# A change to a kernel

A Trainium2 kernel in raw Bass. Each change is traced through the code before it is run; then its result is given, and at the end why.

## The inputs

From the reference program:

~~~python
kernel_name = 'mk_decoder_preln_d1_seqx_r4_3a53ca'
~~~

The reference program's inputs, by name, type and shape:

~~~text
x: float32 [2, 1024, 256]
ctx_1024: float32 [2, 154, 256]
mask_BxS2_ik1: int32 [2, 154]
mask_1xSxS2_ik1: int32 [1, 1024, 154]
L0_attn_ln1_w: float32 [256]
L0_attn_ln1_b: float32 [256]
L0_attn_ln2_w: float32 [256]
L0_attn_ln2_b: float32 [256]
L0_attn_in_proj_w: float32 [1160, 256]
L0_attn_conv_w: float32 [640, 4]
L0_attn_conv_b: float32 [640]
L0_attn_dt_bias: float32 [8]
L0_attn_A_log: float32 [8]
L0_attn_D_param: float32 [8]
L0_attn_norm_w: float32 [512]
L0_attn_out_proj_w: float32 [256, 512]
L0_attn_fc_w: float32 [1024, 256]
L0_attn_fc_b: float32 [1024]
L0_attn_proj_w: float32 [256, 1024]
L0_attn_proj_b: float32 [256]
L0_xattn_Wq: float32 [256, 256]
L0_xattn_bq: float32 [256]
L0_xattn_Wk: float32 [256, 256]
L0_xattn_bk: float32 [256]
L0_xattn_Wv: float32 [256, 256]
L0_xattn_bv: float32 [256]
L0_xattn_Wo: float32 [256, 256]
L0_xattn_bo: float32 [256]
L0_ffn_Wg: float32 [256, 12]
L0_ffn_Wup: float32 [12, 256, 1024]
L0_ffn_bup: float32 [12, 1024]
L0_ffn_Wdown: float32 [12, 1024, 256]
L0_ffn_bdown: float32 [12, 256]
~~~

## The kernel

This version passes the check below. Parts that the changes do not touch are left out, as marked.

~~~python
TW = 128
def build(nc, t):
    import concourse.bass as bass
    from concourse import mybir
    from concourse.alu_op_type import AluOpType as ALU
    from contextlib import ExitStack, contextmanager
    F32, U32, I32 = mybir.dt.float32, mybir.dt.uint32, mybir.dt.int32
    ACT = mybir.ActivationFunctionType
    AX = mybir.AxisListType.X
    ds = bass.ds
    P = 128
    B, L, D = t["x"].shape
    NT = B * L // P
    TG = 4
    NG = NT // TG
    GPB = NG // B
    GW = TG * P
    KB = D // P
    DI = t["out_proj"].shape[0]
    IB = DI // P
    NH = 8
    HD = DI // NH
    NS = 64
    TAPS = 4
    XB = IB + 2
# ... lines 26 to 29 left out
    KT = S2 // 2
# ... lines 31 to 39 left out
    with ExitStack() as ctx:
# ... lines 41 to 44 left out
        ps = ctx.enter_context(nc.psum_tensor("ps", [P, 8, 512], F32))
# ... lines 46 to 48 left out
        ident, upto, after, ones = (consts[:, i, :] for i in range(4))
# ... lines 50 to 56 left out
        EP = t["in_proj"].shape[1]
        win = r1[:, 0:KB * EP].rearrange("p (k e) -> p k e", k=KB)
        wout = r1[:, KB * EP:KB * EP + IB * D].rearrange("p (k d) -> p k d", k=IB)
# ... lines 60 to 74 left out
        CO = {"ln1w": 0, "ln1b": 2, "ln2w": 4, "ln2b": 6, "fcb": 8, "bq": 16, "bk": 18, "normw": 20,
              "convw": 24, "convb": 24 + XB * TAPS}
        RO = {"dtb": 0, "alog": 8, "dpar": 16, "projb": 16 + DI, "bo": 16 + DI + D, "bv": 16 + DI + 2 * D, "tri": 16 + DI + 3 * D,
              "tstart": 16 + DI + 3 * D + E * E}
# ... lines 79 to 90 left out
        nT = sb("nT", [P, KB, GW])
        reg = sb("reg", [P, XB * (GW + 3) + XB * GW + TG * DI])
        o1 = XB * (GW + 3)
        o2 = o1 + XB * GW
        pre = reg[:, 0:o1].rearrange("p (k n) -> p k n", k=XB)
        xbc = reg[:, o1:o2].rearrange("p (k n) -> p k n", k=XB)
        zs = reg[:, o2:o2 + TG * DI].rearrange("p (k n) -> p k n", k=TG)
        gT = reg[:, 0:FB * GW].rearrange("p (k n) -> p k n", k=FB)
        SCR = 11136
        scr = sb("scr", [P, SCR])
# ... lines 101 to 105 left out
        xs = [cut(DI) for _ in range(2)]
        xdt = [cut(DI) for _ in range(2)]
        xw = [cut(DI) for _ in range(2)]
        xsD = [cut(DI) for _ in range(2)]
        bst = [cut(NS) for _ in range(2)]
        gm = [cut(P) for _ in range(2)]
        wgt = [cut(NH * P).rearrange("p (h n) -> p h n", h=NH) for _ in range(2)]
        aU = [cut(NH * P).rearrange("p (h n) -> p h n", h=NH) for _ in range(2)]
        state = cut(DI)
        sdec = cut(DI)
        y1 = cut(DI)
        ygat = [cut(DI) for _ in range(2)]
        at[0] = 0
        qT = cut(KB * GW).rearrange("p (k n) -> p k n", k=KB)
# ... lines 120 to 124 left out
        yT = sb("yT", [P, IB, P])
        sq = sb("sq", [P, DI])
        mk = sb("mk", [P, S2])
        small = {n: sb("s_" + n, [P, TG, NH]) for n in
                 ("raw", "abs", "e", "w", "lw", "wm", "eq", "den", "q", "dt", "a")}
        aneg = sb("aneg", [P, NH])
        cexp = sb("cexp", [P, 3, TG, NH])
# ... lines 132 to 158 left out
        run = cut(E)
        cnt = cut(E)
        cwork = cut(E * max(E, NTOK // TW))
        tabf = cut(2 * E + 1)
        tab = cut(2 * E + 1).bitcast(I32)
        tabc = cut(E).bitcast(I32)
        tilef = cut(MT)
        tiletab = cut(MT).bitcast(I32)
        tstep = cut(E)
        tcmp = cut(MT * E).rearrange("p (k e) -> p k e", k=MT)
        tk = cut(MT)
        xt = cut(SUB * RW).rearrange("p (j n) -> p j n", j=SUB)
        xT = cut(KB * TW).rearrange("p (k n) -> p k n", k=KB)
        meta = cut(SUB * (1 + E)).rearrange("p (j n) -> p j n", j=SUB)
        ysc = cut(SUB * D).rearrange("p (j n) -> p j n", j=SUB)
        ytok = cut(SUB).bitcast(U32)
        eT = gT[:, :, 0:TW]
        x_in, prm_in, mlp_in, att_in = (sem(n) for n in ("x_in", "prm_in", "mlp_in", "att_in"))
        exp_in = [sem(f"exp_in{s}") for s in range(2)]
        acc_in, rows_out, pad_out, xt_in, acc_out = (sem(n) for n in ("acc_in", "rows_out", "pad_out", "xt_in", "acc_out"))
        dve_step = sem("dve_step")
        dve_pad, pool_pad, act_pad, pe_pad, sp_pad = (sem(n) for n in ("dve_pad", "pool_pad", "act_pad", "pe_pad", "sp_pad"))
        dve_names = ("ln_var n_ready nT_ready dt_abs dt_w a_ready conv_done xdt_ready gm_ready w_ready y1_ready "
                     "state_ready yg_ready rms_var h_done wout_ready "
                     "b_var b_n b_nT b_res "
                     "k_flat v_flat kv_ready c_var c_n c_nT c_q c_sc cx_ready c_out c_max "
                     "d_var d_n d_nT d_lg d_shift sel_ready pos_taken pos_ready cw_ready cnt_ready tab_ready xT_ready meta_ready y_sum y_ready aneg_in").split()
        pe_names = ("nT_ps dt_ps x_ps z_ps c_ps xT_ps bg_ps seg_ps off_ps st_ps y_ps yT_ps op_ps "
                    "b_nT_ps b_up_ps b_dn_ps k_ps v_ps c_nT_ps q_ps sc_ps pT_ps val_ps ctx_ps cxT_ps co_ps "
# ... lines 188 to 194 stand in the diff
        def heads(ap):
            return ap.rearrange("p (h n) -> p h n", h=NH)
        def over(ap, n):
            return ap.unsqueeze(2).to_broadcast([ap.shape[0], ap.shape[1], n])
        @contextmanager
        def batch_groups(eng):
            with eng.Fori(0, B) as b:
                with eng.Fori(0, GPB) as gi:
                    yield b, gi, eng.snap(b * GPB + gi)
        def pad_experts(eng, first):
            eng.wait_ge(S["cnt_ready"], 1 + 1)
            with eng.Fori(first, first + E // 2) as e:
                used = eng.value_load(tabc[0:1, ds(e, 1)], min_val=0, max_val=NTOK)
                for r in range(SUB):
                    eng.dma_start(slots[ds(e * ROWS + used + r * P, P), :], padrow).then_inc(pad_out, 16)
        def tap(k, w):
            pp = P if k < IB else NS
            return colv[0:pp, CO["convw"] + k * TAPS + w:CO["convw"] + k * TAPS + w + 1]
        def load_expert(eng, e, s):
            for dst, src in ((wup[s], t["Wup"].rearrange("e (k p) f -> e p k f", p=P)),
                             (wdn[s], t["Wdown"].rearrange("e (k p) d -> e p k d", p=P)),
                             (bup[s][:, :], t["bup"])):
                eng.dma_start(dst, src[ds(e, 1)].squeeze(0)).then_inc(exp_in[s], 16)
            eng.dma_start(bdn[s][:, :], t["bdown"][ds(e, 1)].squeeze(0).partition_broadcast(P)).then_inc(exp_in[s], 16)
        block = ctx.enter_context(nc.Block())
        @block.sync
        def _(sp):
            xv = t["x"].rearrange("b (t p) d -> p (b t) d", p=P)
            sp.dma_start(X[:, :, :], xv).then_inc(x_in, 16)
            prm = [(consts[:, :, :], t["consts"].rearrange("c p n -> p c n")),
                   (headmask[:, :], t["headmask"]), (iota12[:, :], t["iota12"]), (tokid[:, :], t["tokid"]),
                   (colv[:, :], t["cols"]), (rowv[:, :], t["rows"].partition_broadcast(P)),
                   (win, t["in_proj"].rearrange("(k p) e -> p k e", p=P)),
# ... lines 228 to 253 left out
            def read_tile(k):
# ... lines 255 to 257 left out
                sp.sem_inc(sp_pad, 1)
                sp.dma_start(xt, slots[ds(at_row, TW), :].rearrange("(r p) n -> p r n", p=P)).then_inc(xt_in, 16)
            def feed(e, s, another):
# ... lines 261 to 263 left out
                if another:
                    sp.wait_ge(S["dn_ps"], first * SUB + 1)
                    sp.sem_inc(sp_pad, 1)
# ... lines 267 to 276 left out
        def _(dve):
            n = [0]
            def c(ins):
                n[0] += 1
                ins.then_inc(dve_step, 1)
            def f():
                dve.wait_ge(dve_step, n[0])
# ... lines 284 to 288 left out
            TT, TS, STT = dve.tensor_tensor, dve.tensor_scalar, dve.scalar_tensor_tensor
            def moments(a, m, st=st, mean=mean, var=var):
# ... lines 291 to 296 left out
                c(STT(var[:, s], lb[:, s], 0.25, lb[:, s], ALU.mult, ALU.mult))
# ... lines 298 to 300 left out
            for name in dve_names:
                dve.sem_inc(S[name], 1)
# ... lines 303 to 319 left out
                    c(dve.bn_stats(st[:, ds(i, 1), :].squeeze(1), HR[:, ds(i, 1), :].squeeze(1)))
                restart()
            moments(0, NT).then_inc(S["ln_var"], 1)
            dve.wait_ge(prm_in, 8 * 16)
            TS(aneg[:, :], rowv[:, RO["alog"]:RO["alog"] + NH], 80.0, None, ALU.min).then_inc(S["aneg_in"], 1)
            dve.wait_ge(S["aneg_exp"], 1 + 1)
            c(TS(aneg[:, :], aneg[:, :], -1.0, None, ALU.mult))
            for k in range(IB):
                ins = TS(wout[:, k, :], wout[:, k, :], col("normw", k), None, ALU.mult)
                c(ins) if k < IB - 1 else ins.then_inc(S["wout_ready"], 1)
            dve.wait_ge(S["ln_std"], 2 + 1)
            c(dve.reciprocal(rstd[:, :], std[:, :]))
            restart()
            sm = {k: v[:, :, :] for k, v in small.items()}
            with dve.Fori(0, B) as b:
                dve.memset(state[0:NS, :], 0.0).then_inc(S["state_ready"], 1)
                dve.memset(pre[:, :, 0:TAPS - 1], 0.0).then_inc(dve_step, 1)
                dve.wait_ge(dve_step, 1)
                dve.sem_clear(dve_step)
                with dve.Fori(0, GPB) as gi:
                    g = dve.snap(b * GPB + gi)
                    dve.wait_ge(S["nT_ps"], KB * g + 1)
                    dve.wait_ge(S["h_done"], TG * g + 1)
                    dve.sem_inc(dve_pad, 1)
                    for j in range(TG):
                        i = TG * g + j
                        ins = TS(nrm[:, j, :], HR[:, ds(i, 1), :].squeeze(1), mean[:, ds(i, 1)], rstd[:, ds(i, 1)],
                                 ALU.subtract, ALU.mult)
                        c(ins) if j < TG - 1 else ins.then_inc(S["n_ready"], 1)
# ... lines 349 to 359 stand in the diff
                    c(TS(sm["wm"], sm["w"], -1.0, None, ALU.add))
                    f()
                    c(TS(sm["eq"], sm["wm"], 0.0, None, ALU.is_equal))
                    f()
                    c(TT(sm["den"], sm["wm"], sm["eq"], ALU.add))
                    f()
                    c(dve.reciprocal(sm["q"], sm["den"]))
                    f()
# ... lines 368 to 373 stand in the diff
                    c(TT(sm["q"], sm["q"], sm["eq"], ALU.add))
                    f()
                    c(STT(sm["dt"], sm["raw"], 0.0, sm["q"], ALU.max, ALU.add))
                    f()
# ... lines 378 to 395 stand in the diff
                        s = j % 2
                        i = TG * g + j
                        dve.wait_ge(S["xs_ready"], i + 1 + 1)
                        TT(heads(xdt[s]), heads(xs[s]), over(small["dt"][:, j, :], HD), ALU.mult).then_inc(S["xdt_ready"], 1)
                        dve.wait_ge(S["bg_ps"], i + 1 + 1)
                        c(dve.tensor_copy(bst[s], ps[:, 5, 0:NS]))
                        TT(gm[s], ps[:, 5, P:2 * P], upto, ALU.mult).then_inc(S["gm_ready"], 1)
                    def main(j):
                        s = j % 2
                        i = TG * g + j
                        dve.wait_ge(S["gm_ready"], i + 1 + 1)
                        dve.wait_ge(S["e_ready"], i + 1 + 1)
                        TT(wgt[s], wgt[s], gm[s].unsqueeze(1).to_broadcast([P, NH, P]), ALU.mult).then_inc(S["w_ready"], 1)
                        dve.wait_ge(S["off_ps"], i + 1 + 1)
                        dve.wait_ge(S["yg_ready"], i + 1)
                        TT(heads(y1), heads(bank(7)), over(cexp[:, 0, j, :], HD), ALU.mult).then_inc(S["y1_ready"], 1)
                        dve.wait_ge(S["sdec_ready"], i + 1 + 1)
                        dve.wait_ge(S["st_ps"], i + 1 + 1)
                        TT(state[0:NS, :], sdec[0:NS, :], ps[0:NS, 0, :], ALU.add).then_inc(S["state_ready"], 1)
                        dve.wait_ge(S["xsD_ready"], i + 1 + 1)
                        dve.wait_ge(S["y1_ready"], i + 1 + 1)
                        c(TT(y1, y1, xsD[s], ALU.add))
                        f()
# ... lines 419 to 424 stand in the diff
                    before(0)
                    for j in range(TG):
                        if j + 1 < TG:
                            before(j + 1)
                        main(j)
                    dve.wait_ge(S["ss_ready"], TG * g + TG + 1)
                    TS(sv[:, :], ss[:, :], 1.0 / DI, EPS, ALU.mult, ALU.add).then_inc(S["rms_var"], 1)
                    dve.wait_ge(S["rms_std"], g + 1 + 1)
                    c(dve.reciprocal(srs[:, :], sstd[:, :]))
                    f()
                    for j in range(TG):
                        i = TG * g + j
                        dve.wait_ge(S["op_ready"], i + 1 + 1)
                        hr = HR[:, ds(i, 1), :].squeeze(1)
                        STT(hr, nrm[:, j, :], srs[:, j:j + 1], hr, ALU.mult, ALU.add).then_inc(S["h_done"], 1)
                    restart()
            def mlp_norm(g):
                for j in range(TG):
                    c(dve.bn_stats(gst[:, j, :], HR[:, ds(TG * g + j, 1), :].squeeze(1)))
                f()
                moments(0, TG, gst, gmean, gvar).then_inc(S["b_var"], 1)
                dve.wait_ge(S["b_std"], g + 1 + 1)
                c(dve.reciprocal(grstd, gstd))
                f()
                dve.wait_ge(S["b_nT_ps"], KB * g + 1)
                for j in range(TG):
                    ins = TS(nrm[:, j, :], HR[:, ds(TG * g + j, 1), :].squeeze(1), gmean[:, j:j + 1], grstd[:, j:j + 1],
                             ALU.subtract, ALU.mult)
                    c(ins) if j < TG - 1 else ins.then_inc(S["b_n"], 1)
            def mlp_turned(g):
                for k in range(KB):
                    dve.wait_ge(S["b_nT_ps"], KB * g + k + 1 + 1)
                    TS(nT[:, k, :], bank(k), col("ln2w", k), col("ln2b", k), ALU.mult, ALU.add).then_inc(S["b_nT"], 1)
# ... lines 458 to 464 left out
            def block_stats(g):
                dve.wait_ge(S["b_x"], TG * g + TG + 1)
                dve.sem_inc(dve_pad, 1)
# ... lines 468 to 495 left out
            for k in range(KB):
                for b in range(B):
                    c(TT(kbd[:, k, b, :].rearrange("p (h s) -> p h s", h=8),
                         kTs[k][:, b * S2:(b + 1) * S2].unsqueeze(1).to_broadcast([P, 8, S2]),
# ... lines 500 to 518 left out
            def gate_rows(gg):
                dve.wait_ge(S["d_std"], gg + 1 + 1)
                dve.wait_ge(S["rows_gone"], gg + 1)
                dve.sem_inc(dve_pad, 1)
# ... lines 523 to 527 left out
            def gate_turned(gg, k):
                dve.wait_ge(S["d_nT_ps"], KB * gg + k + 1 + 1)
                dve.sem_inc(dve_pad, 1)
                dve.tensor_copy(nT[:, k, :], bank(0)).then_inc(S["d_nT"], 1)
            def gate_top(gg):
                dve.wait_ge(S["lg_ps"], gg + 1 + 1)
                dve.sem_inc(dve_pad, 1)
                dve.tensor_copy(lg, ps[:, 0, 0:TG * E].rearrange("p (j e) -> p j e", j=TG)).then_inc(S["d_lg"], 1)
                dve.wait_ge(S["d_lg"], gg + 1 + 1)
                dve.sem_inc(dve_pad, 1)
# ... lines 538 to 542 left out
                TT(tsh, top[:, :, 0:3], top[:, :, 0:1].to_broadcast([P, TG, 3]), ALU.subtract).then_inc(S["d_shift"], 1)
                f()
                c(dve.tensor_copy(tixf, tix))
            def gate_select(gg):
                f()
                c(TT(oh, iota12[:, :].unsqueeze(1).unsqueeze(1).to_broadcast([P, TG, 3, E]),
                     tixf[:, :, 0:3].unsqueeze(3).to_broadcast([P, TG, 3, E]), ALU.is_equal))
# ... lines 550 to 562 left out
            def gate_weights(gg):
                dve.wait_ge(S["d_exp"], gg + 1 + 1)
                dve.sem_inc(dve_pad, 1)
# ... lines 566 to 571 left out
                c(TT(pick, oh, tw.unsqueeze(3).to_broadcast([P, TG, 3, E]), ALU.mult))
# ... lines 573 to 576 left out
            def gate_slots(gg):
                dve.wait_ge(S["cw_ready"], gg + 1 + 1)
                dve.wait_ge(S["pos_ps"], gg + 1 + 1)
                dve.sem_inc(dve_pad, 1)
                c(TT(pos, ps[:, 0, 0:TG * E].rearrange("p (j e) -> p j e", j=TG),
                     run.unsqueeze(1).to_broadcast([P, TG, E]), ALU.add))
                f()
                TT(run, run, ps[:, 0, TG * E:(TG + 1) * E], ALU.add).then_inc(S["pos_taken"], 1)
                c(TT(pick, oh, pos.unsqueeze(2).to_broadcast([P, TG, 3, E]), ALU.mult))
# ... lines 586 to 595 left out
            def att_turned(g, k):
                dve.wait_ge(S["c_nT_ps"], KB * g + k + 1 + 1)
                dve.tensor_copy(nT[:, k, :], bank(0)).then_inc(S["c_nT"], 1)
            def att_query(g):
                for k in range(KB):
                    dve.wait_ge(S["q_ps"], KB * g + k + 1 + 1)
                    TS(qT[:, k, :], bank(2 + k), col("bq", k), 1.0 / DK ** 0.5, ALU.add, ALU.mult).then_inc(S["c_q"], 1)
            def att_scores(g, u):
# ... lines 604 to 611 left out
                TT(sc[s].rearrange("p (c h) n -> p c h n", c=2),
                   ps[:, 2 + 2 * s:4 + 2 * s, 0:2 * S2].rearrange("p c (h n) -> p c h n", h=2),
                   mk[:, :].unsqueeze(1).unsqueeze(1).to_broadcast([P, 2, 2, S2]), ALU.add).then_inc(S["c_sc"], 1)
                dve.wait_ge(S["c_sc"], 16 * g + u + 1 + 1)
                dve.sem_inc(dve_pad, 1)
# ... lines 617 to 619 left out
            def att_normalise(g, j):
                dve.wait_ge(S["ctx_ps"], TG * g + j + 1 + 1)
                dve.sem_inc(dve_pad, 1)
# ... lines 623 to 626 left out
            def att_output(g, j):
# ... lines 628 to 634 left out
                dve.sem_inc(dve_pad, 1)
# ... lines 636 to 704 left out
            c(TT(cv, over(cnt, NK), rowv[:, RO["tstart"] + E:RO["tstart"] + E + NK].unsqueeze(1).to_broadcast([P, E, NK]), ALU.is_gt))
# ... lines 706 to 711 left out
            c(TT(cv, tabf[:, 0:E].unsqueeze(1).to_broadcast([P, E, E]),
# ... lines 713 to 725 left out
            c(TT(tcmp, over(tk, E), tabf[:, E:2 * E].unsqueeze(1).to_broadcast([P, MT, E]), ALU.is_ge))
            f()
            c(TT(tcmp, tcmp, tstep.unsqueeze(1).to_broadcast([P, MT, E]), ALU.mult))
# ... lines 729 to 731 left out
            c(STT(tilef, tk, float(TW), tilef, ALU.mult, ALU.add))
# ... lines 733 to 744 left out
            with dve.Fori(0, E // 2) as ep:
                for s in range(2):
                    e = dve.snap(2 * ep + s)
                    dve.wait_ge(exp_in[s], 4 * 16 * ep + 4 * 16)
                    dve.sem_inc(dve_pad, 1)
                    tiles = dve.value_load(tab[0:1, ds(e, 1)], min_val=1, max_val=NTOK // TW)
                    first = dve.value_load(tab[0:1, ds(E + e, 1)], min_val=0, max_val=60)
                    with dve.Fori(0, tiles) as j:
                        k = dve.snap(first + j)
                        dve.wait_ge(S["u_ps"], HB * k + HB + 1)
                        take_rows(k + 1)
                        for r in range(SUB):
                            dve.wait_ge(S["y_gone"], SUB * k + 1)
                            dve.wait_ge(S["meta_ready"], k + 1 + 1)
                            dve.wait_ge(S["dn_ps"], SUB * k + r + 1 + 1)
                            dve.sem_inc(dve_pad, 1)
                            TT(ysc[:, r, :], ps[:, 6 + r, 0:D], bdn[s][:, :], ALU.add).then_inc(S["y_sum"], 1)
                            dve.tensor_copy(ytok[:, r:r + 1], meta[:, r, 0:1]).then_inc(S["y_ready"], 1)
                            dve.wait_ge(S["y_sum"], SUB * k + r + 1 + 1)
                            TS(ysc[:, r, :], ysc[:, r, :], meta[:, r, ds(e + 1, 1)], None, ALU.mult).then_inc(S["y_ready"], 1)
                        dve.wait_ge(S["y_ready"], 2 * SUB * (k + 1) + 1)
                        dve.sem_inc(dve_pad, 1)
                        take_meta(k + 1)
        @block.scalar
        def _(act):
            A = act.activation
            for name in act_names:
                act.sem_inc(S[name], 1)
            for r in range(2):
                act.wait_ge(S["ln_var"], r + 1 + 1)
                A(std[:, :], var[:, :], ACT.Sqrt).then_inc(S["ln_std"], 1)
                if r == 0:
# ... lines 777 to 802 stand in the diff
                A(cexp[:, :, :, :].rearrange("p a j h -> p (a j h)"), bank(7, 3 * TG * NH), ACT.Exp).then_inc(S["c_exp"], 1)
# ... lines 804 to 809 stand in the diff
                    A(wgt[s].rearrange("p (c h) n -> p c (h n)", c=2), ps[:, 2:4, :], ACT.Exp).then_inc(S["e_ready"], 1)
                def squares(j):
                    i = TG * g + j
                    act.wait_ge(S["yg_ready"], i + 1 + 1)
                    act.wait_ge(S["ss_ready"], i + 1)
                    A(sq[:, :], ygat[j % 2], ACT.Square, accum_out=ss[:, j:j + 1]).then_inc(S["ss_ready"], 1)
                def out_turned(j):
                    act.wait_ge(S["yT_ps"], TG * g + j + 1 + 1)
                    A(yT[:, :, :].rearrange("p k n -> p (k n)"), bank(1), ACT.Copy).then_inc(S["yT_ready"], 1)
                def out_kept(j):
                    act.wait_ge(S["op_ps"], TG * g + j + 1 + 1)
                    A(nrm[:, j, :], ps[:, 1, 0:D], ACT.Copy).then_inc(S["op_ready"], 1)
                before(0)
                for j in range(TG):
# ... lines 824 to 832 stand in the diff
                out_kept(TG - 1)
            def mlp_std(g):
                act.wait_ge(S["b_var"], g + 1 + 1)
                act.sem_inc(act_pad, 1)
                A(gstd, gvar, ACT.Sqrt).then_inc(S["b_std"], 1)
            def mlp_hidden(g):
                act.wait_ge(S["b_dn_ps"], TG * g + 1)
                for m in range(FB):
                    act.wait_ge(S["b_up_ps"], FB * g + m + 1 + 1)
                    A(gT[:, m, :], bank(2 + m % 4), ACT.Gelu, bias=col("fcb", m)).then_inc(S["b_gel"], 1)
            mlp_std(0)
            with act.Fori(0, NG - 1) as g:
                mlp_hidden(g)
                mlp_std(act.snap(g + 1))
            mlp_hidden(NG - 1)
            act.wait_ge(S["c_var"], 1 + 1)
            A(std[:, :], var[:, :], ACT.Sqrt).then_inc(S["c_std"], 1)
            def att_exp(g, u):
                s = u % 2
                act.wait_ge(S["c_sub"], 16 * g + u + 1 + 1)
                act.sem_inc(act_pad, 1)
                A(pr[s], sc[s], ACT.Exp).then_inc(S["p_ready"], 1)
            def gate_std(gg):
                act.wait_ge(S["d_var"], gg + 1 + 1)
                act.sem_inc(act_pad, 1)
                A(gstd, gvar, ACT.Ln).then_inc(S["d_ln"], 1)
                act.wait_ge(S["d_ln"], gg + 1 + 1)
                act.sem_inc(act_pad, 1)
                A(grstd, gstd, ACT.Exp, scale=-0.5).then_inc(S["d_std"], 1)
            def gate_exp(gg):
                act.wait_ge(S["d_shift"], gg + 1 + 1)
                act.sem_inc(act_pad, 1)
                A(tex[:, :, :], tsh[:, :, :], ACT.Exp).then_inc(S["d_exp"], 1)
            def att_group(g, following, gated):
                for u in range(16):
                    act.wait_ge(S["pT_ps"], 16 * g + u + 1 + 1)
                    A(pT[u % 2][0:KT, :, :].rearrange("p (c h) n -> p c (h n)", c=2), ps[0:KT, 6:8, :], ACT.Copy).then_inc(S["pT_ready"], 1)
# ... lines 870 to 881 left out
            def att_turn(g, j):
                act.wait_ge(S["cxT_ps"], TG * g + j + 1 + 1)
                A(cxT.rearrange("p k n -> p (k n)"), ps[:, 0, 0:D], ACT.Copy).then_inc(S["cxT_ready"], 1)
# ... lines 885 to 894 left out
            def hidden(e, s, ep):
# ... lines 896 to 898 left out
                act.sem_inc(act_pad, 1)
                with act.Fori(0, tiles) as j:
                    k = act.snap(first + j)
                    act.wait_ge(S["dn_ps"], SUB * k + 1)
                    for m in range(HB):
                        act.wait_ge(S["u_ps"], HB * k + m + 1 + 1)
                        A(eT[:, m, :], bank(2 + m % 4, TW), ACT.Gelu, bias=bup[s][:, m:m + 1]).then_inc(S["d_gel"], 1)
            with act.Fori(0, E // 2) as ep:
                for s in range(2):
                    hidden(act.snap(2 * ep + s), s, ep)
        @block.gpsimd
        def _(pool):
            TT = pool.tensor_tensor
            for name in pool_names:
                pool.sem_inc(S[name], 1)
            with batch_groups(pool) as (b, _, g):
                def log_decays(j):
                    if j > 1:
                        pool.wait_ge(S["seg_ps"], TG * g + j - 1 + 1)
                    TT(aU[j % 2], upto.unsqueeze(1).to_broadcast([P, NH, P]), over(small["a"][:, j, :], P), ALU.mult).then_inc(S["aU_ready"], 1)
                def weighted(j):
                    s = j % 2
                    if j == 0:
                        pool.wait_ge(S["c_exp"], g + 1 + 1)
                    pool.wait_ge(S["xdt_ready"], TG * g + j + 1 + 1)
                    TT(heads(xw[s]), heads(xdt[s]), over(cexp[:, 1, j, :], HD), ALU.mult).then_inc(S["xw_ready"], 1)
                def skipped(j):
                    s = j % 2
                    pool.wait_ge(S["xs_ready"], TG * g + j + 1 + 1)
                    TT(xsD[s], xs[s], rowv[:, RO["dpar"]:RO["dpar"] + DI], ALU.mult).then_inc(S["xsD_ready"], 1)
                def decayed(j):
                    pool.wait_ge(S["state_ready"], TG * g + j + b + 1 + 1)
# ... lines 931 to 948 stand in the diff
                for j in range(TG):
                    if j + 1 < TG:
                        weighted(j + 1)
                    if j + 2 < TG:
                        log_decays(j + 2)
                    decayed(j)
                    if j + 1 < TG:
                        skipped(j + 1)
            with pool.Fori(0, NT) as i:
                pool.wait_ge(S["b_res"], i + 1 + 1)
                pool.sem_inc(pool_pad, 1)
                xr = X[:, ds(i, 1), :].squeeze(1)
                TT(xr, xr, HR[:, ds(i, 1), :].squeeze(1), ALU.add).then_inc(S["b_x"], 1)
            pool.wait_ge(S["kv_ready"], 1 + 1)
            def att_shift(g, u):
                s = u % 2
                pool.wait_ge(S["c_max"], 16 * g + u + 1 + 1)
                TT(sc[s], sc[s], over(smx[s][:, :], S2), ALU.subtract).then_inc(S["c_sub"], 1)
            def scatter(j, r):
                pool.indirect_dma_start(slots, bass.IndirectOffsetOnAxis(ap=posk[:, 3 * j + r:3 * j + r + 1], axis=0),
                                        rowx[:, j, :], None).then_inc(rows_out, 16)
            def scattered(gg):
                pool.wait_ge(rows_out, 3 * TG * 16 * gg + 3 * TG * 16)
                pool.sem_inc(S["rows_gone"], 1)
            def att_group(g, following, gated):
                for u in range(2, 16):
                    att_shift(g, u)
                    if gated is not None and u >= 10:
                        if u == 10:
                            pool.wait_ge(S["pos_ready"], gated + 1 + 1)
                            pool.sem_inc(pool_pad, 1)
# ... lines 980 to 994 left out
                scatter(n // 3, n % 3)
            pool.wait_ge(acc_in, 16 * (NG + 1))
            pool.wait_ge(S["tab_ready"], 1 + 1)
            with pool.Fori(0, E) as e:
                tiles = pool.value_load(tab[0:1, ds(e, 1)], min_val=1, max_val=NTOK // TW)
                first = pool.value_load(tab[0:1, ds(E + e, 1)], min_val=0, max_val=60)
                with pool.Fori(0, tiles) as j:
                    k = pool.snap(first + j)
                    for r in range(SUB):
                        pool.wait_ge(S["y_ready"], 2 * (SUB * k + r + 1) + 1)
                        pool.sem_inc(pool_pad, 1)
                        pool.indirect_dma_start(t["out"], bass.IndirectOffsetOnAxis(ap=ytok[:, r:r + 1], axis=0),
                                                ysc[:, r, :], None, compute_op=ALU.add).then_inc(acc_out, 16)
                        pool.wait_ge(acc_out, 16 * (SUB * k + r + 1))
                        pool.sem_inc(S["y_gone"], 1)
        @block.tensor
        def _(pe):
            mm = pe.matmul
            for name in pe_names:
                pe.sem_inc(S[name], 1)
            pe.wait_ge(prm_in, 8 * 16)
            def turn_group(ready, done, g, src=nrm):
                pe.wait_ge(S[ready], g + 1 + 1)
                for k in range(KB):
                    for j in range(TG):
                        ins = pe.transpose(ps[:, k, j * P:(j + 1) * P], src[:, j, k * P:(k + 1) * P], ident)
                    ins.then_inc(S[done], 1)
            pe.wait_ge(S["wout_ready"], 1 + 1)
            with batch_groups(pe) as (b, _, g):
# ... lines 1024 to 1049 stand in the diff
                for r, lhs in enumerate((upto, after, ones)):
                    ins = mm(ps[:, 7, r * TG * NH:(r + 1) * TG * NH], lhs, av, start=True, stop=True)
                ins.then_inc(S["c_ps"], 1)
                def before(j):
                    i = TG * g + j
                    tok = slice(j * P, (j + 1) * P)
                    if j == 0:
                        pe.wait_ge(S["x_act"], XB * g + XB + 1)
                    pe.wait_ge(S["xs_ready"], i + 1)
                    for k in range(IB):
                        ins = pe.transpose(ps[:, 4, k * P:(k + 1) * P], xbc[:, k, tok], ident)
                    ins.then_inc(S["xT_ps"], 1)
                    pe.wait_ge(S["gm_ready"], i + 1)
                    mm(ps[:, 5, P:2 * P], xbc[0:NS, IB, tok], xbc[0:NS, IB + 1, tok], start=True, stop=True)
                    pe.transpose(ps[:, 5, 0:NS], xbc[0:NS, IB, tok], ident[0:NS, 0:NS]).then_inc(S["bg_ps"], 1)
                    pe.wait_ge(S["aU_ready"], i + 1 + 1)
                    pe.wait_ge(S["e_ready"], i + 1)
                    for r in range(2):
                        ins = mm(bank(2 + r), after, aU[j % 2][:, r * 4:(r + 1) * 4, :].rearrange("p h n -> p (h n)"), start=True, stop=True)
                    ins.then_inc(S["seg_ps"], 1)
                def main(j):
                    s = j % 2
                    i = TG * g + j
                    tok = slice(j * P, (j + 1) * P)
                    if j == 0:
                        pe.wait_ge(S["c_exp"], g + 1 + 1)
                        pe.wait_ge(S["z_act"], TG * g + TG + 1)
                    pe.wait_ge(S["y1_ready"], i + 1)
                    pe.wait_ge(S["state_ready"], i + b + 1 + 1)
                    mm(bank(7), xbc[0:NS, IB + 1, tok], state[0:NS, :], start=True, stop=True).then_inc(S["off_ps"], 1)
                    pe.wait_ge(S["xw_ready"], i + 1 + 1)
                    pe.wait_ge(S["gm_ready"], i + 1 + 1)
                    mm(ps[0:NS, 0, :], bst[s], xw[s], start=True, stop=True).then_inc(S["st_ps"], 1)
                    pe.wait_ge(S["yg_ready"], i + 1)
                    pe.wait_ge(S["w_ready"], i + 1 + 1)
                    for h in range(NH):
                        ins = mm(ps[:, 6, h * HD:(h + 1) * HD], wgt[s][:, h, :], xdt[s][:, h * HD:(h + 1) * HD], start=True, stop=True)
                    ins.then_inc(S["y_ps"], 1)
                def out_turn(j):
# ... lines 1089 to 1091 left out
                    for k in range(IB):
                        ins = pe.transpose(ps[:, 1, k * P:(k + 1) * P], ygat[j % 2][:, k * P:(k + 1) * P], ident)
                    ins.then_inc(S["yT_ps"], 1)
                def out_project(j):
                    pe.wait_ge(S["yT_ready"], TG * g + j + 1 + 1)
                    for k in range(IB):
                        ins = mm(ps[:, 1, 0:D], yT[:, k, :], wout[:, k, :], start=(k == 0), stop=(k == IB - 1))
# ... lines 1099 to 1110 left out
                pe.wait_ge(S["state_ready"], TG * g + TG + b + 1 + 1)
            pe.wait_ge(att_in, 8 * 16)
            pe.wait_ge(S["h_done"], NT + 1)
            for m in range(KB):
                for k in range(KB):
                    ins = mm(ps[:, m, 0:B * S2], wk[:, k, m * P:(m + 1) * P], ctxT[:, k, :], start=(k == 0), stop=(k == KB - 1))
                ins.then_inc(S["k_ps"], 1)
            for kt in range(2):
                for b in range(B):
                    for k in range(KB):
                        c0 = b * S2 + kt * KT
                        ins = mm(ps[0:KT, 2 + kt * B + b, 0:D], ctxT[:, k, c0:c0 + KT], wv[:, k, :], start=(k == 0), stop=(k == KB - 1))
                    ins.then_inc(S["v_ps"], 1)
            pe.wait_ge(mlp_in, 2 * 16)
            def mlp_up(g):
                pe.wait_ge(S["b_nT"], KB * g + KB + 1)
                for m in range(FB):
                    pe.wait_ge(S["b_gel"], FB * g + max(m - 3, 0) + 1)
                    for k in range(KB):
                        ins = mm(bank(2 + m % 4), wfc[:, k, m * P:(m + 1) * P], nT[:, k, :], start=(k == 0), stop=(k == KB - 1))
                    ins.then_inc(S["b_up_ps"], 1)
            def mlp_down(g, j):
                pe.wait_ge(S["b_res"], TG * g + max(j - 1, 0) + 1)
                for m in range(FB):
                    if j == 0:
                        pe.wait_ge(S["b_gel"], FB * g + m + 1 + 1)
                    ins = mm(ps[:, 6 + j % 2, 0:D], gT[:, m, j * P:(j + 1) * P], wproj[:, m, :], start=(m == 0), stop=(m == FB - 1))
# ... lines 1138 to 1159 left out
            def gate_logits(gg):
                pe.wait_ge(S["d_nT"], KB * gg + KB + 1)
                for j in range(TG):
                    for k in range(KB):
                        ins = mm(ps[:, 0, j * E:(j + 1) * E], nT[:, k, j * P:(j + 1) * P], wg[:, k, :], start=(k == 0), stop=(k == KB - 1))
                ins.then_inc(S["lg_ps"], 1)
            def gate_slots(gg):
# ... lines 1167 to 1169 left out
                mm(ps[:, 0, 0:E], upto, own[:, 0:E], start=True, stop=True)
                mm(ps[:, 0, E:TG * E], upto, own[:, E:], start=True, stop=False)
                mm(ps[:, 0, E:TG * E], ones, prior[:, 0:(TG - 1) * E], start=False, stop=True)
                ins = mm(ps[:, 0, TG * E:(TG + 1) * E], ones, prior[:, (TG - 1) * E:], start=True, stop=True)
# ... lines 1174 to 1183 left out
            def att_query(g):
                pe.wait_ge(S["c_nT"], KB * g + KB + 1)
                for m in range(KB):
                    for k in range(KB):
                        ins = mm(bank(2 + m), wq[:, k, m * P:(m + 1) * P], nT[:, k, :], start=(k == 0), stop=(k == KB - 1))
                    ins.then_inc(S["q_ps"], 1)
            def att_scores(g, u):
# ... lines 1191 to 1195 left out
                for r in range(2):
                    c0 = (4 * q + 2 * r) * S2
                    ins = mm(ps[:, 2 + 2 * s + r, 0:2 * S2], qT[:, k, j * P:(j + 1) * P],
                             kbd[:, k, ds(g // GPB, 1), c0:c0 + 2 * S2].squeeze(1), start=True, stop=True)
# ... lines 1200 to 1210 left out
            def att_values(g, u):
# ... lines 1212 to 1215 left out
                for h in range(4):
                    hh = 4 * q + h
                    for kt in range(2):
                        ins = mm(ps[:, 1, hh * (DK + 1):(hh + 1) * (DK + 1)], pT[s][0:KT, 2 * h + kt, :],
# ... lines 1220 to 1232 left out
            def att_output(g, j):
                i = TG * g + j
                pe.wait_ge(S["cxT_ready"], i + 1 + 1)
                for k in range(KB):
                    ins = mm(ps[:, 0, D:2 * D], cxT[:, k, :], wo[:, k, :], start=(k == 0), stop=(k == KB - 1))
# ... lines 1238 to 1297 left out
            with pe.Fori(0, E // 2) as ep:
                for s in range(2):
                    e = pe.snap(2 * ep + s)
                    pe.wait_ge(exp_in[s], 4 * 16 * ep + 4 * 16)
                    pe.sem_inc(pe_pad, 1)
                    tiles = pe.value_load(tab[0:1, ds(e, 1)], min_val=1, max_val=NTOK // TW)
                    first = pe.value_load(tab[0:1, ds(E + e, 1)], min_val=0, max_val=60)
                    with pe.Fori(0, tiles) as j:
                        k = pe.snap(first + j)
                        pe.wait_ge(S["xT_ready"], k + 1 + 1)
                        for m in range(HB):
                            pe.wait_ge(S["d_gel"], HB * k + max(m - 3, 0) + 1)
                            for c in range(KB):
                                ins = mm(bank(2 + m % 4, TW), wup[s][:, c, m * P:(m + 1) * P], xT[:, c, :], start=(c == 0), stop=(c == KB - 1))
                            ins.then_inc(S["u_ps"], 1)
                        pe.wait_ge(S["y_ready"], 2 * SUB * k + 1)
                        for r in range(SUB):
                            for m in range(HB):
# ... lines 1316 to 1319 left out
                                ins = mm(ps[:, 6 + r, 0:D], eT[:, m, r * P:(r + 1) * P], wdn[s][:, m, :], start=(m == 0), stop=(m == HB - 1))
# ... lines 1321 to 1330 left out
    P = 128
# ... lines 1332 to 1373 left out
~~~

## The check

Each version is built for the chip and then run in the instruction-level simulator with its race detector on. The run must end, and the outputs must be finite and agree with the reference within bounds. A version can fail by a data race, a semaphore race, a deadlock, NaN or inf, wrong values, a read of memory that it has not written, or a refusal by the build. The simulator fills memory that was never written with NaN and refuses most reads of bytes that still belong to an earlier tile.

## Change 1, to the kernel above

~~~diff
--- before.py
+++ after.py
@@ -188,7 +188,7 @@
                     "d_nT_ps lg_ps pos_ps t_ps u_ps dn_ps").split()
         act_names = ("op_ready ln_std dt_e dt_lw x_ev x_act z_act c_exp xs_ready e_ready ss_ready rms_std yT_ready "
                      "b_std b_gel c_std p_ready pT_ready cxT_ready d_ln d_std d_exp d_gel aneg_exp").split()
-        pool_names = "aU_ready conv_mul conv_part conv_last xsD_ready xw_ready sdec_ready b_x c_sub rows_gone y_gone".split()
+        pool_names = "aU_ready xsD_ready xw_ready sdec_ready b_x c_sub rows_gone y_gone".split()
         S = {n: sem(n) for n in dve_names + pe_names + act_names + pool_names}
         def bank(i, n=512):
             return ps[:, i, 0:n]
@@ -349,11 +349,22 @@
                     for k in range(KB):
                         dve.wait_ge(S["nT_ps"], KB * g + k + 1 + 1)
                         TS(nT[:, k, :], bank(k), col("ln1w", k), col("ln1b", k), ALU.mult, ALU.add).then_inc(S["nT_ready"], 1)
+                    def convolve(k, taps):
+                        for kk in (k, k + 1):
+                            dve.wait_ge(S["x_ev"], XB * g + kk + 1 + 1)
+                        for w in taps:
+                            for kk in (k, k + 1):
+                                pp = P if kk < IB else NS
+                                ins = STT(xbc[0:pp, kk, :], pre[0:pp, kk, w:w + GW], tap(kk, w), xbc[0:pp, kk, :], ALU.mult, ALU.add)
+                                c(ins) if w < TAPS - 2 else ins.then_inc(S["conv_done"], 1)
+                            f()
+                    convolve(0, range(TAPS - 1))
                     dve.wait_ge(S["dt_ps"], g + 1 + 1)
                     c(TT(sm["raw"], bank(7, TG * NH).rearrange("p (j h) -> p j h", j=TG),
                          rowv[:, RO["dtb"]:RO["dtb"] + NH].unsqueeze(1).to_broadcast([P, TG, NH]), ALU.add))
                     f()
                     STT(sm["abs"], sm["raw"], -1.0, sm["raw"], ALU.mult, ALU.max).then_inc(S["dt_abs"], 1)
+                    convolve(2, range(TAPS - 1))
                     dve.wait_ge(S["dt_e"], g + 1 + 1)
                     TS(sm["w"], sm["e"], 1.0, None, ALU.add).then_inc(S["dt_w"], 1)
                     dve.wait_ge(S["dt_w"], g + 1 + 1)
@@ -368,6 +379,7 @@
                     c(TT(sm["q"], sm["q"], sm["e"], ALU.mult))
                     c(TT(sm["eq"], sm["eq"], sm["e"], ALU.mult))
                     f()
+                    convolve(4, range(TAPS - 2))
                     dve.wait_ge(S["dt_lw"], g + 1 + 1)
                     c(TT(sm["q"], sm["q"], sm["lw"], ALU.mult))
                     f()
@@ -378,18 +390,9 @@
                     c(TT(sm["a"], sm["dt"], aneg[:, :].unsqueeze(1).to_broadcast([P, TG, NH]), ALU.mult))
                     f()
                     TS(sm["a"], sm["a"], -104.0, None, ALU.max).then_inc(S["a_ready"], 1)
-                    for k in range(XB - 1):
-                        pp = P if k < IB else NS
-                        dve.wait_ge(S["x_ev"], XB * g + k + 1 + 1)
-                        for w in range(TAPS - 1):
-                            ins = STT(xbc[0:pp, k, :], pre[0:pp, k, w:w + GW], tap(k, w), xbc[0:pp, k, :], ALU.mult, ALU.add)
-                            if w < TAPS - 2:
-                                c(ins)
-                                f()
-                            else:
-                                ins.then_inc(S["conv_done"], 1)
-                    dve.wait_ge(S["conv_last"], g + 1 + 1)
-                    dve.wait_ge(S["conv_done"], (XB - 1) * g + XB - 1 + 1)
+                    convolve(4, range(TAPS - 2, TAPS - 1))
+                    dve.wait_ge(S["conv_done"], XB * g + XB + 1)
+                    dve.sem_inc(dve_pad, 1)
                     c(dve.tensor_copy(pre[:, 0:IB, 0:TAPS - 1], pre[:, 0:IB, GW:GW + TAPS - 1]))
                     c(dve.tensor_copy(pre[0:NS, IB:XB, 0:TAPS - 1], pre[0:NS, IB:XB, GW:GW + TAPS - 1]))
                     def before(j):
@@ -419,6 +422,9 @@
                         dve.wait_ge(S["y_ps"], i + 1 + 1)
                         c(TT(y1, bank(6), y1, ALU.add))
                         f()
+                        if j >= 2:
+                            dve.wait_ge(S["ss_ready"], i - 1 + 1)
+                            dve.wait_ge(S["yT_ps"], i - 1 + 1)
                         TT(ygat[s], y1, zs[:, j, :], ALU.mult).then_inc(S["yg_ready"], 1)
                     dve.wait_ge(S["c_exp"], g + 1 + 1)
                     dve.wait_ge(S["z_act"], TG * g + TG + 1)
@@ -777,26 +783,23 @@
                     act.wait_ge(S["aneg_in"], 1 + 1)
                     A(aneg[:, :], aneg[:, :], ACT.Exp).then_inc(S["aneg_exp"], 1)
             with act.Fori(0, NG) as g:
-                act.wait_ge(S["dt_abs"], g + 1 + 1)
-                A(small["e"][:, :, :], small["abs"][:, :, :], ACT.Exp, scale=-1.0).then_inc(S["dt_e"], 1)
+                act.wait_ge(S["conv_done"], XB * g + 1)
+                for k in range(XB):
+                    if k == 2:
+                        act.wait_ge(S["dt_abs"], g + 1 + 1)
+                        A(small["e"][:, :, :], small["abs"][:, :, :], ACT.Exp, scale=-1.0).then_inc(S["dt_e"], 1)
+                    pp = P if k < IB else NS
+                    act.wait_ge(S["x_ps"], XB * g + k + 1 + 1)
+                    A(xbc[0:pp, k, :], ps[0:pp, k % 4, :], ACT.Copy, scale=tap(k, TAPS - 1))
+                    A(pre[0:pp, k, TAPS - 1:TAPS - 1 + GW], ps[0:pp, k % 4, :], ACT.Copy).then_inc(S["x_ev"], 1)
                 act.wait_ge(S["dt_w"], g + 1 + 1)
                 A(small["lw"][:, :, :], small["w"][:, :, :], ACT.Ln).then_inc(S["dt_lw"], 1)
-                act.wait_ge(S["conv_done"], (XB - 1) * g + 1)
-                act.wait_ge(S["conv_last"], g + 1)
+                for j in range(TG):
+                    act.wait_ge(S["z_ps"], TG * g + j + 1 + 1)
+                    A(zs[:, j, :], bank(2 + j % 2), ACT.Silu).then_inc(S["z_act"], 1)
                 for k in range(XB):
                     pp = P if k < IB else NS
-                    act.wait_ge(S["x_ps"], XB * g + k + 1 + 1)
-                    A(xbc[0:pp, k, :], ps[0:pp, k % 2, :], ACT.Copy, scale=tap(k, TAPS - 1))
-                    A(pre[0:pp, k, TAPS - 1:TAPS - 1 + GW], ps[0:pp, k % 2, :], ACT.Copy).then_inc(S["x_ev"], 1)
-                for j in range(TG):
-                    act.wait_ge(S["z_ps"], TG * g + j + 1 + 1)
-                    A(zs[:, j, :], bank(j % 2), ACT.Silu).then_inc(S["z_act"], 1)
-                for k in range(XB):
-                    pp = P if k < IB else NS
-                    if k < XB - 1:
-                        act.wait_ge(S["conv_done"], (XB - 1) * g + k + 1 + 1)
-                    else:
-                        act.wait_ge(S["conv_last"], g + 1 + 1)
+                    act.wait_ge(S["conv_done"], XB * g + k + 1 + 1)
                     A(xbc[0:pp, k, :], xbc[0:pp, k, :], ACT.Silu,
                       bias=colv[0:pp, CO["convb"] + k:CO["convb"] + k + 1]).then_inc(S["x_act"], 1)
                 act.wait_ge(S["c_ps"], g + 1 + 1)
@@ -804,6 +807,9 @@
                 def before(j):
                     s = j % 2
                     i = TG * g + j
+                    if j >= 2:
+                        act.wait_ge(S["xdt_ready"], i - 1 + 1)
+                        act.wait_ge(S["xsD_ready"], i - 1 + 1)
                     act.wait_ge(S["xT_ps"], i + 1 + 1)
                     A(xs[s], bank(4), ACT.Copy).then_inc(S["xs_ready"], 1)
                     act.wait_ge(S["seg_ps"], i + 1 + 1)
@@ -824,9 +830,10 @@
                     if j + 1 < TG:
                         before(j + 1)
                     if j > 0:
+                        squares(j - 1)
                         out_turned(j - 1)
                         out_kept(j - 1)
-                    squares(j)
+                squares(TG - 1)
                 out_turned(TG - 1)
                 act.wait_ge(S["rms_var"], g + 1 + 1)
                 A(sstd[:, :], sv[:, :], ACT.Sqrt).then_inc(S["rms_std"], 1)
@@ -931,18 +938,6 @@
                     TT(heads(sdec[0:NS, :]), heads(state[0:NS, :]), over(cexp[0:NS, 2, j, :], HD), ALU.mult).then_inc(S["sdec_ready"], 1)
                 pool.wait_ge(S["a_ready"], g + 1 + 1)
                 log_decays(0)
-                k = XB - 1
-                pool.wait_ge(S["x_ev"], XB * g + XB + 1)
-                pool.wait_ge(S["state_ready"], TG * g + b + 1 + 1)
-                for w in range(TAPS - 1):
-                    n = (TAPS - 1) * g + w
-                    if w > 0:
-                        pool.wait_ge(S["conv_part"], (TAPS - 2) * g + w + 1)
-                        pool.sem_inc(pool_pad, 1)
-                    TT(sdec[0:NS, :], pre[0:NS, k, w:w + GW], tap(k, w).to_broadcast([NS, GW]), ALU.mult).then_inc(S["conv_mul"], 1)
-                    pool.wait_ge(S["conv_mul"], n + 1 + 1)
-                    pool.sem_inc(pool_pad, 1)
-                    TT(xbc[0:NS, k, :], xbc[0:NS, k, :], sdec[0:NS, :], ALU.add).then_inc(S["conv_part" if w < TAPS - 2 else "conv_last"], 1)
                 log_decays(1)
                 weighted(0)
                 skipped(0)
@@ -1024,26 +1019,28 @@
                 pe.wait_ge(S["h_done"], TG * g + 1)
                 turn_group("n_ready", "nT_ps", g)
                 pe.wait_ge(S["nT_ready"], KB * g + KB + 1)
-                for j in range(TG):
-                    for k in range(KB):
-                        ins = mm(ps[:, 7, j * NH:(j + 1) * NH], nT[:, k, j * P:(j + 1) * P], win[:, k, EP - NH:EP],
-                                 start=(k == 0), stop=(k == KB - 1))
-                ins.then_inc(S["dt_ps"], 1)
                 for m in range(XB):
+                    if m == 2:
+                        for j in range(TG):
+                            for k in range(KB):
+                                ins = mm(ps[:, 7, j * NH:(j + 1) * NH], nT[:, k, j * P:(j + 1) * P], win[:, k, EP - NH:EP],
+                                         start=(k == 0), stop=(k == KB - 1))
+                        ins.then_inc(S["dt_ps"], 1)
+                        pe.wait_ge(S["e_ready"], TG * g + 1)
                     c0 = DI + (m * P if m < IB else DI + (m - IB) * NS)
                     w = P if m < IB else NS
-                    if m >= 2:
-                        pe.wait_ge(S["x_ev"], XB * g + m - 1 + 1)
+                    if m >= 4:
+                        pe.wait_ge(S["x_ev"], XB * g + m - 3 + 1)
                     for k in range(KB):
-                        ins = mm(ps[0:w, m % 2, :], win[:, k, c0:c0 + w], nT[:, k, :], start=(k == 0), stop=(k == KB - 1))
+                        ins = mm(ps[0:w, m % 4, :], win[:, k, c0:c0 + w], nT[:, k, :], start=(k == 0), stop=(k == KB - 1))
                     ins.then_inc(S["x_ps"], 1)
                 for j in range(TG):
                     if j < 2:
-                        pe.wait_ge(S["x_ev"], XB * g + XB - 1 + j + 1)
+                        pe.wait_ge(S["x_ev"], XB * g + 3 + j + 1)
                     else:
                         pe.wait_ge(S["z_act"], TG * g + j - 1 + 1)
                     for k in range(KB):
-                        ins = mm(bank(j % 2), nT[:, k, j * P:(j + 1) * P], win[:, k, 0:DI], start=(k == 0), stop=(k == KB - 1))
+                        ins = mm(bank(2 + j % 2), nT[:, k, j * P:(j + 1) * P], win[:, k, 0:DI], start=(k == 0), stop=(k == KB - 1))
                     ins.then_inc(S["z_ps"], 1)
                 pe.wait_ge(S["a_ready"], g + 1 + 1)
                 av = small["a"][:, :, :].rearrange("p j h -> p (j h)")
~~~

### Trace

1. Hunks in order.
 - `pool_names` loses `conv_mul conv_part conv_last`.
 - DVE gains `convolve(k, taps)` over chunk pairs (0,1), (2,3), (4,5), touching `pre`, `xbc`, `x_ev`, `conv_done`, `dve_step`; the old loop goes.
 - DVE `main(j)` gains waits on `ss_ready` and `yT_ps` before `ygat`.
 - Act drains x chunks from bank `k % 4`, with the dt Exp at k == 2 and Ln afterwards; z moves to banks 2 and 3.
 - Act `before(j)` gains waits on `xdt_ready`, `xsD_ready`; `squares` runs one step later.
 - Pool loses its convolution through `sdec`.
 - PE moves the dt matmuls to m == 2, adds an `e_ready` wait, and uses banks `m % 4` for x and `2 + j % 2` for z.

2. Sizes. `bank(4)` fills `xs` of width DI, and four transposes of 128 columns fit a bank: DI = 512, IB = 4, XB = 6, GW = 512, TG = 4. `nT` turns through the low banks 0 to KB-1, and `ps[:, 1, 0:D]` with `ps[:, 0, D:2 * D]` gives D = 256, KB = 2. Each named semaphore starts at 1 from its owner's `sem_inc`.

3. `conv_done` count. `ins.then_inc(S["conv_done"], 1)` fires at w = 2 for each chunk: two in `convolve(0, ...)`, two in `convolve(2, ...)`, none in `convolve(4, range(2))`, two in the final call. That is 6 per group, in chunk order 0..5. For g = 0 DVE waits for 7 and act for k = 5 waits 0+5+2 = 7. For g = 1 act starts at 7 and DVE ends at 13. All increments come from DVE, so no other increment can meet a wait. The three removed names have no visible user left.

4. Convolution data order. Each tap is followed by `f()`, so w = 1 starts after w = 0 on both chunks; w = 2 of chunks 4 and 5 starts after later `f()` calls as well. Could DVE read `xbc` before act's first copy completes, since only the `pre` copy increments `x_ev`? Act is strict FIFO, as the Trainium skill's TensorE page on queue depths states, and the unchanged pair in the earlier code relied on the same completing increment for exactly this read. Chunks 4 and 5 use 64 partitions in both engines, so no unwritten partition is read.

5. Tail of `pre`. DVE copies `pre[..., GW:GW+3]` into 0:3 after `conv_done` is full. Act's first write of `pre` in the next group no longer follows `dt_abs`. Is the tail copy still before it? Act waits `x_ps` of chunk 0, PE issues it after `nT_ready` of that group, and DVE produces that after the tail copies and several `f()` waits that count them. Ordered. Next-group `xbc` writes wait for the same `x_ps`, which follows every PE read of `xbc`.

6. PSUM banks for x. Banks 0 and 1 are read by DVE before `nT_ready`. m = 0, 1 write banks 0, 1; m = 2, 3 write 2, 3 after `e_ready >= TG*g+1`, meaning all seg reads of the earlier group are over (1 at g = 0, 5 at g = 1). m = 4 waits `x_ev >= 6g+2`, chunk 0 drained, and writes bank 0. m = 5 waits 6g+3, chunk 1 drained, and writes bank 1.

7. Banks for z. j = 0 waits 6g+4, chunk 2 drained, bank 2; j = 1 waits 6g+5, chunk 3 drained, bank 3; j = 2 and 3 wait for z 0 and 1. Then seg of `before(0)` writes banks 2 and 3. What keeps it off act's reads of z 2 and 3? `x_act >= 6g+7`: all six in-place Silu instructions follow every z Silu on act's FIFO, and PE waits for it. The bank 0 write of st follows `z_act`, and its x chunk 4 is long drained. Bank 7 at m == 2 follows `h_done`, so the off product of the last group has been read; c_ps writes bank 7 after `a_ready`, behind DVE's read of dt.

8. Cycle check at the group front. Act k = 0, 1 need x_ps 0, 1 only. DVE `convolve(0)` needs these. PE issues dt, then x 2, 3. DVE raises `dt_abs`; act does Exp and chunks 2..5; PE's m = 4, 5 need only chunks 0, 1. DVE `convolve(2)` proceeds, then `dt_e`, `dt_w`, `convolve(4)`, then `dt_lw`. Act reaches Ln after chunk 5 and needs `dt_w`, raised before DVE asks for chunks 4 and 5. No cycle.

9. dt chain values. `q` and `eq` have an `f()` before `convolve(4, ...)`; `lw` is read after `dt_lw`. The interposed calls write only `xbc`. The count n[0] rises by 12 from convolutions instead of 10, and all are executed per group before `restart()`.

10. Pool. Removing the block removes waits on `x_ev`, `state_ready` and itself. `log_decays(1)` rewrites `aU[1]`, last read by PE in the earlier group; `a_ready` depends on a later `dt_ps`, so it is past. `weighted(0)` keeps `c_exp` and `xdt_ready`. `decayed(0)` waits `state_ready >= TG*g+b+2` before `sdec`. For `xsD[0]` at j = 2, `weighted(2)` waits for `xdt_ready` of item 2, which DVE raises after `main(0)` read `xsD[0]`.

11. New waits. Act j = 2: `xdt_ready >= i` and `xsD_ready >= i`, i.e. item i-2 done; pool's `skipped(0)` and `skipped(1)` come before anything needing act's item 2 or 3. DVE j = 2: `ss_ready >= i`, `yT_ps >= i`, item 0. Act does `before(2)`, then `squares(0)` at j = 1; `before(2)` needs PE and pool work that needs only DVE `main(0)` at most. At j = 2, `squares(1)` follows `before(3)`, whose inputs need DVE `before(2)`. PE's loop order for `out_turn` is left out; act's `out_turned(j - 1)` in trip j must be served before PE's `main(j + 1)` for the chain to move. Final: `squares(3)` precedes `rms_var`, so all four sums exist.

12. The added waits cover `ygat[s]` against both readers, square and transpose. `sq` is written by act alone with its own wait. Scalar and shape operands of the STT are those of the old loop, with GW columns in SBUF.

13. Forecast. The riskiest new access is seg writing banks 2 and 3 after z; `x_act` closes it. The remaining doubt is PE's hidden loop order against the `yT_ps` wait. Nothing printed breaks, so the version should pass.

Verdict before the run: it passes the check (chance of passing: 87 in 100).

### Result

The version passed the check.

## Why change 1 passed

A near version failed with a data race:

~~~text
RaceCondition: Single-core race (core 0)
WRITE(scr) without proper synchronization with prior op READ(scr) which is Pool instruction #9, but this WRITE is only synchronized with Pool instructions through #8.
Prior Instruction I-3450 :  PL TensorTensor wait:S[xs_ready]>=R[Pool_tmp_3445] out=[dt.float32@scr_set+3072:[[11136, 128], [1, 512]]] in=[dt.float32@scr_set:[[11136, 128], [1, 512]], dt.float32@rowv_set+16:[[1548, 128], [1, 512]]] op=AluOpType.mult  update:S[xsD_ready]++1
[cut]
~~~

From that version to this one:

~~~diff
--- before.py
+++ after.py
@@ -808,4 +808,7 @@
                     s = j % 2
                     i = TG * g + j
+                    if j >= 2:
+                        act.wait_ge(S["xdt_ready"], i - 1 + 1)
+                        act.wait_ge(S["xsD_ready"], i - 1 + 1)
                     act.wait_ge(S["xT_ps"], i + 1 + 1)
                     A(xs[s], bank(4), ACT.Copy).then_inc(S["xs_ready"], 1)
~~~

The weak point is act's `A(xs[s], bank(4), ACT.Copy)` at j = 2, which overwrites `xs[0]`. Its readers for item 0 are DVE's `xdt` multiply and Pool's `skipped(0)`. In the earlier kernel, act ran `squares(0)` before `before(2)`. Its wait on `yg_ready` covered both reads, because DVE raises `yg_ready` only after its own `xdt` multiply and after waiting on `xsD_ready`. Change 1 moves `squares(j - 1)` behind `before(j + 1)`, so that cover is gone.

`act.wait_ge(S["xdt_ready"], i - 1 + 1)` and `act.wait_ge(S["xsD_ready"], i - 1 + 1)` restore it. Each semaphore starts at 1 and item m brings it to m + 2, so the value i means item i - 2 is done, the last user of that slot.

The near version differs only by these lines. Its message names the Pool read at `scr_set` with output at `scr_set+3072`. Counting the cuts of 512 elements, these are `xs[0]` and `xsD[0]`, so the read is `skipped` on slot 0. The writing instruction is cut from the message; it is likely act's copy. The rule, taken from the message, is that a write must be synchronized with the prior read. A version lacking only the `xdt_ready` wait was not run.

On a chip. No chip run of this version is shown, and a pass in the simulator leaves that open.

The trace in hindsight. The forecast was right, but only partly for the deciding reason. Step 11 counted the new act waits correctly (value i, item i - 2 done), yet tested them only for deadlock and did not say that they guard `xs[s]`. Step 13 named the seg write to banks 2 and 3 as riskiest; the near run shows that, without those two waits, the reuse of `xs[0]` is not ordered behind Pool's read. It does not show whether DVE's read needed a wait of its own. Step 4 leaned partly on what "the earlier code relied on". Step 11's remark on PE's `out_turn` order rested on left-out lines; the pass settles that doubt and the hidden loop order of step 13, in the simulator.

To carry over. When a change moves an instruction later on an engine's queue, list what its wait also protected for the instructions that now precede it, here the reuse of a two-slot buffer read by two other engines. Then check that a new wait reaches every reader of the slot, with the count for item i - 2.
